# Pipelined linear, LoRA, grouped quantisation and adapter-selected residual layers

A Trainium2 kernel in raw Bass, and a series of changes to it. Each change is traced through the code, then its result is given.

The kernel passes eight batches through a linear layer with a LoRA term, a grouped quantisation, an adapter-selected linear layer and a low-rank layer, each with a residual. Steps 0 to 9 overlap three stages: step `s` runs layer 0 and quantisation for batch `s` (`stage_a`), layer 2 for batch `s - 1` (`stage_b`) and layer 3 for batch `s - 2` (`stage_c`). The activation engine writes rounded float32r "hi" parts, the vector engine or Pool subtracts to get the "lo" parts, and the tensor engine adds three products in PSUM. SP streams inputs, weights and results by DMA, and in the last steps `w0_hi`, `w0_lo`, `x_hi` and `x_lo` are reused for the last batch's layer 2. Every cross-engine order is an explicit counting semaphore, with most waits computed from the step number.

## The inputs

The reference program's inputs, by name, type and shape:

~~~text
x: float32 [8, 256, 1024]
itok_B_0_2: int32 [8]
condB_thresholds: float32 [8]
condB_deltas: float32 [8]
condB_zeropoints: float32 [8]
itok_B_3_7: int32 [8]
L0_cond_W: float32 [1024, 1024]
L0_cond_lora_A: float32 [5, 1024, 32]
L0_cond_lora_B_w: float32 [1024, 32]
L2_cond_weight: float32 [8, 1024, 1024]
L3_cond_A: float32 [8, 1024, 16]
L3_cond_B: float32 [8, 16, 1024]
~~~

## The kernel

This version passes the check below.

~~~python
from contextlib import ExitStack
import concourse.bass as bass
import numpy as np
from concourse import mybir
ALU = mybir.AluOpType
ACT = mybir.ActivationFunctionType
F32 = mybir.dt.float32
F32R = mybir.dt.float32r
BF16 = mybir.dt.bfloat16
I16 = mybir.dt.int16
I32 = mybir.dt.int32
P = 128
B, S, D = 8, 256, 1024
T = D // P
BW = T * S
UW = BW // 2
CW = BW // 4
QUAD = 32
R0 = 32
R3 = 16
G = 8
TOP_LEVEL = 63.0
ROUND = 12582912.0
CANDS = 3
MASKS = 3
K_SPLIT = 2
K_WHOLE = T - K_SPLIT
STEEP = 2.0 ** 40
BELOW_ONE = 1.0 - 2.0 ** -24
POOL_GROUPS = (1, 2, 3, 4, 5, 6, 7)
def build(nc, x, labels, adapters, thresholds, deltas, zeropoints, w0, a0, b0, w2, b3, a3, out):
    with ExitStack() as ctx:
        def sb(name, shape, dt):
            return ctx.enter_context(nc.sbuf_tensor(name, shape, dt))
        def ps(name, shape):
            return ctx.enter_context(nc.psum_tensor(name, shape, F32))
        def sem(name):
            return ctx.enter_context(nc.semaphore(name))
        w0_hi = sb("w0_hi", [P, T, T * P], F32R)
        w0_lo = sb("w0_lo", [P, T, T * P], F32R)
        w2_sb = sb("w2_sb", [P, T, T * P], F32)
        w2_hi = sb("w2_hi", [P, 2, 2, K_SPLIT * P], F32R)
        w2_lo = sb("w2_lo", [P, 2, 2, K_SPLIT * P], F32R)
        x2_hi = sb("x2_hi", [P, K_SPLIT * S], F32R)
        x2_lo = sb("x2_lo", [P, K_SPLIT * S], F32R)
        x_raw = sb("x_raw", [P, BW], F32)
        x_hi = sb("x_hi", [P, 2, BW], F32R)
        x_lo = sb("x_lo", [P, 2, BW], F32R)
        a0_raw = sb("a0_raw", [P, T, R0], F32)
        a0_split = sb("a0_split", [P, T, 4, R0], F32R)
        b0_split = sb("b0_split", [P, D], F32R)
        low_split = sb("low_split", [P, S], F32R)
        magnitude = sb("magnitude", [P, UW], F32)
        cand = sb("cand", [P, CANDS, UW], F32)
        mask = sb("mask", [P, MASKS, UW], BF16)
        x2 = sb("x2", [P, 2, BW], F32)
        x3 = sb("x3", [P, BW], F32)
        result = sb("result", [P, 2, CW], F32)
        b3_raw = sb("b3_raw", [P, T, R3], F32)
        b3_wide = sb("b3_wide", [P, T, 4, QUAD], F32)
        a3_raw = sb("a3_raw", [P, D], F32)
        a3_split = sb("a3_split", [P, D], F32R)
        bx_split = sb("bx_split", [P, S], F32R)
        ident = sb("ident", [P, P], F32)
        zero = sb("zero", [P, 1], F32)
        table_warmup = sb("table_warmup", [P, 1], F32)
        thr = sb("thr", [P, G], F32)
        delta = sb("delta", [P, G], F32)
        zp = sb("zp", [P, G], F32)
        sorted_thr = sb("sorted_thr", [P, G], F32)
        thr_bias = sb("thr_bias", [P, G], F32)
        inv_delta = sb("inv_delta", [P, G], F32)
        top = sb("top", [P, G], F32)
        lower = sb("lower", [P, G], F32)
        upper = sb("upper", [P, G], F32)
        label_ids = sb("label_ids", [1, B], I32)
        adapter_ids = sb("adapter_ids", [1, B], I32)
        l0_ps = ps("l0_ps", [P, 2, UW])
        l2_ps = ps("l2_ps", [P, 2, CW])
        l3_ps = ps("l3_ps", [P, CW])
        bx_ps = ps("bx_ps", [P, CW])
        ids_loaded = sem("ids_loaded")
        params_loaded = sem("params_loaded")
        b0_loaded = sem("b0_loaded")
        w0_loaded = [sem(f"w0_loaded{o}") for o in range(T)]
        x_loaded = sem("x_loaded")
        a0_loaded = sem("a0_loaded")
        w2_loaded = [sem(f"w2_loaded{q}") for q in range(4)]
        b3_loaded = sem("b3_loaded")
        a3_loaded = sem("a3_loaded")
        out_stored = [sem(f"out_stored{q}") for q in range(4)]
        ident_zeroed = sem("ident_zeroed")
        ident_ready = sem("ident_ready")
        gaps_zeroed = sem("gaps_zeroed")
        param_step = sem("param_step")
        sp_waited = sem("sp_waited")
        dve_waited = sem("dve_waited")
        pool_waited = sem("pool_waited")
        diag_added = sem("diag_added")
        w0_hi_done = sem("w0_hi_done")
        w0_split_done = sem("w0_split_done")
        b0_hi_done = sem("b0_hi_done")
        b0_split_done = sem("b0_split_done")
        x_hi_done = sem("x_hi_done")
        x_split_done = sem("x_split_done")
        a0_hi_done = sem("a0_hi_done")
        a0_split_done = sem("a0_split_done")
        low_done = sem("low_done")
        low_hi_done = sem("low_hi_done")
        low_split_done = sem("low_split_done")
        l0_done = sem("l0_done")
        mag_done = sem("mag_done")
        rounded = sem("rounded")
        masked = sem("masked")
        scaled_dve = sem("scaled_dve")
        scaled_pool = sem("scaled_pool")
        clipped = sem("clipped")
        merged = sem("merged")
        zeroed = sem("zeroed")
        x2_done = sem("x2_done")
        l2_done = sem("l2_done")
        x3_done = sem("x3_done")
        x2_hi_done = sem("x2_hi_done")
        x2_split_done = sem("x2_split_done")
        w2_hi_done = sem("w2_hi_done")
        w2_split_done = sem("w2_split_done")
        last_x2_hi_done = sem("last_x2_hi_done")
        last_x2_split_done = sem("last_x2_split_done")
        last_w2_hi_done = sem("last_w2_hi_done")
        last_w2_split_done = sem("last_w2_split_done")
        b3_done = sem("b3_done")
        a3_hi_done = sem("a3_hi_done")
        a3_split_done = sem("a3_split_done")
        bx_done = sem("bx_done")
        bx_hi_done = sem("bx_hi_done")
        bx_split_done = sem("bx_split_done")
        l3_done = sem("l3_done")
        out_done = sem("out_done")
        pool_share = len(POOL_GROUPS)
        dve_share = G - pool_share
        def all_steps(engine, step):
            step(0, 0, True, False, False)
            step(1, 1, True, True, False)
            with engine.Fori(1, B // 2 - 1) as pair:
                s = pair * 2
                step(s, 0, True, True, True)
                step(s + 1, 1, True, True, True)
            step(B - 2, 0, True, True, True)
            step(B - 1, 1, True, True, True)
            step(B, 0, False, True, True)
            step(B + 1, 1, False, False, True)
        def first(s):
            return isinstance(s, int) and s == 0
        def has_next(s):
            return not (isinstance(s, int) and s >= B - 1)
        def w2_split_at(s):
            return ((0, 6), (1, 0)) if isinstance(s, int) and s == 1 else ((1, 2), (1, 4))
        def low_rank_at(s):
            if first(s):
                return 0, 6
            return (1, 4) if isinstance(s, int) and s == 1 else (1, 6)
        def l0_unit(s, half):
            if isinstance(s, int) and s == 1 and half == 1:
                return l2_ps[:, :, :].rearrange("p n w -> p (n w)")
            return l0_ps[:, half, :]
        def l2_bank(s, q):
            if isinstance(s, int) and s == 1:
                return l0_ps[:, 1, (q % 2) * CW:(q % 2 + 1) * CW]
            return l2_ps[:, q % 2, :]
        def l3_bank(s, q):
            if isinstance(s, int) and s >= B:
                return l0_ps[:, q // 2, (q % 2) * CW:(q % 2 + 1) * CW]
            return l3_ps[:, :]
        def result_chunk(s, parity, q):
            if isinstance(s, int) and s >= B:
                return x2[:, parity, q * CW:(q + 1) * CW]
            return result[:, q % 2, :]
        block = ctx.enter_context(nc.Block())
        @block.sync
        def _(sp):
            def load_x(n):
                sp.dma_start(x_raw[:, :], x[bass.ds(n, 1)].rearrange("b p w -> p (b w)")).then_inc(x_loaded, 16)
            def load_a0(n):
                label = sp.value_load(label_ids[0:1, bass.ds(n, 1)], min_val=0, max_val=a0.shape[0] - 1)
                sp.dma_start(a0_raw[:, :, :].rearrange("p k r -> p (k r)"),
                             a0[bass.ds(label, 1)].rearrange("l p w -> p (l w)")).then_inc(a0_loaded, 16)
            for q in range(4):
                sp.sem_inc(out_stored[q], 1)
            load_x(0)
            sp.dma_start(w2_sb[:, 0, :], w0[0]).then_inc(w0_loaded[0], 16)
            sp.dma_start(label_ids[:, :], labels.rearrange("(a n) -> a n", a=1)).then_inc(ids_loaded, 16)
            sp.dma_start(adapter_ids[:, :], adapters.rearrange("(a n) -> a n", a=1)).then_inc(ids_loaded, 16)
            sp.dma_start(w2_sb[:, 1, :], w0[1]).then_inc(w0_loaded[1], 16)
            sp.wait_ge(ids_loaded, 2 * 16)
            load_a0(0)
            for q in range(4):
                sp.dma_start(a3_raw[q * QUAD:(q + 1) * QUAD, :], b0).then_inc(b0_loaded, 16)
            sp.dma_start(w2_sb[:, 2, :], w0[2]).then_inc(w0_loaded[2], 16)
            for dst, src in ((thr, thresholds), (delta, deltas), (zp, zeropoints)):
                sp.dma_start(dst[:, :], src.rearrange("(a n) -> a n", a=1).to_broadcast([P, G]))\
                  .then_inc(params_loaded, 16)
            for o in range(3, T):
                sp.dma_start(w2_sb[:, o, :], w0[o]).then_inc(w0_loaded[o], 16)
            sp.wait_ge(x_split_done, 1)
            load_x(1)
            sp.wait_ge(a0_split_done, 1)
            load_a0(1)
            def step(s, parity, stage_a, stage_b, stage_c):
                if stage_a and not first(s) and has_next(s):
                    sp.wait_ge(x_split_done, s + 1)
                    sp.sem_inc(sp_waited, 1)
                    load_x(s + 1)
                    sp.wait_ge(a0_split_done, s + 1)
                    sp.sem_inc(sp_waited, 1)
                    load_a0(s + 1)
                if stage_b:
                    adapter = sp.value_load(adapter_ids[0:1, bass.ds(s - 1, 1)], min_val=0, max_val=b3.shape[0] - 1)
                    if stage_c:
                        sp.wait_ge(b3_done, s - 1)
                        sp.sem_inc(sp_waited, 1)
                        sp.wait_ge(a3_split_done, (s - 1) * 2)
                        sp.sem_inc(sp_waited, 1)
                    else:
                        sp.wait_ge(gaps_zeroed, 2)
                    sp.dma_start(b3_raw[:, :, :].rearrange("p k r -> p (k r)"),
                                 b3[bass.ds(adapter, 1)].rearrange("l p w -> p (l w)")).then_inc(b3_loaded, 16)
                    for q in range(4):
                        sp.dma_start(a3_raw[q * QUAD:q * QUAD + R3, :],
                                     a3[bass.ds(adapter, 1)].rearrange("l r w -> r (l w)")).then_inc(a3_loaded, 16)
                if stage_a:
                    adapter = sp.value_load(adapter_ids[0:1, bass.ds(s, 1)], min_val=0, max_val=b3.shape[0] - 1)
                for q in range(4):
                    if stage_a:
                        if first(s):
                            sp.wait_ge(w0_split_done, 2 * q + 2)
                        else:
                            sp.wait_ge(l2_done, (s - 1) * 4 + (q + 1))
                            sp.sem_inc(sp_waited, 1)
                        sp.dma_start(w2_sb[:, 2 * q:2 * q + 2, :],
                                     w2[bass.ds(adapter, 1), q].rearrange("l p o w -> p (l o) w"))\
                          .then_inc(w2_loaded[q], 16)
                    if stage_c:
                        sp.wait_ge(out_done, (s - 2) * 4 + (q + 1))
                        sp.sem_inc(sp_waited, 1)
                        sp.dma_start(out[bass.ds(s - 2, 1), q].rearrange("b p w -> p (b w)"),
                                     result_chunk(s, parity, q)).then_inc(out_stored[q], 16)
            all_steps(sp, step)
            for q in range(4):
                sp.wait_ge(out_stored[q], 16 * B + 1)
        @block.gpsimd
        def _(pool):
            pool.memset(ident[:, :], 0.0).then_inc(ident_zeroed, 1)
            pool.wait_ge(ident_zeroed, 1)
            pool.affine_select(out=ident[:, :], in_=ident[:, :], compare_op=ALU.not_equal, fill=1.0,
                               base=0, pattern=[[-1, P]], channel_multiplier=1).then_inc(ident_ready, 1)
            pool.memset(zero[:, :], 0.0).then_inc(ident_ready, 1)
            pool.memset(b3_wide[:, :, :, :], 0.0).then_inc(gaps_zeroed, 1)
            pool.wait_ge(b0_split_done, 1)
            pool.memset(a3_raw[:, :], 0.0).then_inc(gaps_zeroed, 1)
            def rescale(s, half, stage_b):
                if stage_b and (half, 0) in w2_split_at(s):
                    split_w2(s, 3)
                for k in POOL_GROUPS:
                    c = cand[:, k % CANDS, :]
                    pool.wait_ge(rounded, (s * 2 + half) * G + (k + 1))
                    pool.sem_inc(pool_waited, 1)
                    pool.tensor_scalar(c, c, -ROUND, delta[:, k:k + 1], ALU.add, ALU.mult)\
                        .then_inc(scaled_pool, 1)
                    if stage_b and (half, k) in w2_split_at(s):
                        split_w2(s, 2 + w2_split_at(s).index((half, k)))
            def split_w2(s, q):
                pool.wait_ge(w2_hi_done, (s - 1) * 4 + (q + 1))
                pool.sem_inc(pool_waited, 1)
                pool.tensor_tensor(w2_lo[:, q % 2, :, :], w2_sb[:, 2 * q:2 * q + 2, K_WHOLE * P:],
                                   w2_hi[:, q % 2, :, :].bitcast(F32), ALU.subtract).then_inc(w2_split_done, 1)
            def step(s, parity, stage_a, stage_b, stage_c):
                if stage_a and stage_b:
                    split_w2(s, 0)
                    split_w2(s, 1)
                elif stage_b:
                    for o in range(2):
                        pool.wait_ge(last_w2_hi_done, o + 1)
                        pool.tensor_tensor(w0_lo[:, o, :], w2_sb[:, o, :], w0_hi[:, o, :].bitcast(F32), ALU.subtract)\
                            .then_inc(last_w2_split_done, 1)
                if stage_c:
                    pool.wait_ge(b3_loaded, (s - 1) * 16)
                    if not stage_b:
                        pool.wait_ge(bx_done, s - 2)
                    pool.sem_inc(pool_waited, 1)
                    pool.tensor_copy(b3_wide[:, :, :, 0:R3],
                                     b3_raw[:, :, :].unsqueeze(2).to_broadcast([P, T, 4, R3])).then_inc(b3_done, 1)
                    pool.wait_ge(a3_hi_done, s - 1)
                    pool.wait_ge(b3_done, s - 1)
                    for n, q in enumerate((1, 3)):
                        rows = slice(q * QUAD, q * QUAD + R3)
                        pool.tensor_tensor(a3_split[rows, :], a3_raw[rows, :],
                                           a3_split[rows, :].bitcast(F32), ALU.subtract)\
                            .then_inc(a3_split_done, 1)
                        pool.wait_ge(a3_split_done, (s - 2) * 2 + (n + 1))
                if stage_a:
                    rescale(s, 0, stage_b)
                    rescale(s, 1, stage_b)
            pool.wait_ge(params_loaded, 3 * 16)
            all_steps(pool, step)
        @block.scalar
        def _(act):
            def split_w0(o):
                act.wait_ge(diag_added, o + 1)
                act.activation(w0_hi[:, o, :], w2_sb[:, o, :], ACT.Copy).then_inc(w0_hi_done, 1)
            def split_batch(s, parity):
                act.wait_ge(x_loaded, (s + 1) * 16)
                act.activation(x_hi[:, parity, :], x_raw[:, :], ACT.Copy).then_inc(x_hi_done, 1)
                if first(s):
                    split_w0(0)
                act.wait_ge(a0_loaded, (s + 1) * 16)
                act.activation(a0_split[:, :, :, :], a0_raw[:, :, :].unsqueeze(2).to_broadcast([P, T, 4, R0]),
                               ACT.Copy).then_inc(a0_hi_done, 1)
            def low_rank_hi(s):
                act.wait_ge(low_done, s + 1)
                if not first(s):
                    act.wait_ge(l0_done, s * 2)
                act.activation(low_split[:, :], bx_ps[:, 0:S], ACT.Copy).then_inc(low_hi_done, 1)
            act.wait_ge(ident_ready, 2)
            act.activation(table_warmup[:, :], zero[:, :], ACT.Abs)
            split_batch(0, 0)
            for o in range(T):
                if o > 0:
                    split_w0(o)
                else:
                    act.wait_ge(b0_loaded, 4 * 16)
                    act.activation(b0_split[:, :], a3_raw[:, :], ACT.Copy, scale=0.5).then_inc(b0_hi_done, 1)
                if o == 1:
                    low_rank_hi(0)
            def split_bx(s):
                act.wait_ge(bx_done, s - 1)
                act.activation(bx_split[:, :], bx_ps[:, 0:S], ACT.Copy).then_inc(bx_hi_done, 1)
            def split_x2(s, parity):
                if not (isinstance(s, int) and s == 1):
                    act.wait_ge(l2_done, (s - 1) * 4)
                act.wait_ge(x2_done, s * 2)
                act.activation(x2_hi[:, :], x2[:, 1 - parity, K_WHOLE * S:], ACT.Copy).then_inc(x2_hi_done, 1)
            def split_w2(s, q):
                if not (isinstance(s, int) and s == 1 and q < 2):
                    act.wait_ge(l2_done, (s - 1) * 4 + (q - 1))
                act.wait_ge(w2_loaded[q], s * 16)
                act.activation(w2_hi[:, q % 2, :, :], w2_sb[:, 2 * q:2 * q + 2, K_WHOLE * P:], ACT.Copy)\
                   .then_inc(w2_hi_done, 1)
            def last_split_w2(o):
                act.wait_ge(w2_loaded[o // 2], 16 * B)
                act.activation(w0_hi[:, o, :], w2_sb[:, o, :], ACT.Copy).then_inc(last_w2_hi_done, 1)
            def quantise(s, half, parity, stage_b, stage_c):
                unit = s * 2 + half
                src = l0_unit(s, half)
                act.wait_ge(l0_done, 4 if isinstance(s, int) and s == 1 else unit + 1)
                if not (first(s) and half == 0):
                    act.wait_ge(masked, unit * G)
                act.activation(magnitude[:, :], src, ACT.Abs).then_inc(mag_done, 1)
                def candidate(k):
                    if k >= CANDS:
                        act.wait_ge(merged, unit * G + (k - CANDS + 1))
                    elif not (first(s) and half == 0):
                        act.wait_ge(merged, unit * G - (G - 1 - k) % CANDS)
                    act.activation(cand[:, k % CANDS, :], src, ACT.Identity, bias=ROUND,
                                   scale=inv_delta[:, k:k + 1]).then_inc(rounded, 1)
                def test(j):
                    if j >= MASKS:
                        act.wait_ge(merged, unit * G + (j - MASKS + 2))
                    elif not (first(s) and half == 0):
                        if j == 0:
                            act.wait_ge(merged, unit * G)
                        elif j == 1:
                            act.wait_ge(zeroed, unit)
                    act.activation(mask[:, j % MASKS, :], magnitude[:, :], ACT.Relu, bias=thr_bias[:, j:j + 1],
                                   scale=-STEEP * BELOW_ONE).then_inc(masked, 1)
                if stage_b and (half, 0) in w2_split_at(s):
                    split_w2(s, 3)
                candidate(0)
                candidate(1)
                if half == 0 and stage_b:
                    split_x2(s, parity)
                act.wait_ge(mag_done, unit + 1)
                for k in range(2, G):
                    test(k - 2)
                    candidate(k)
                    if k == 2 and half == 0 and stage_c:
                        split_bx(s)
                    if stage_b and (half, k) in w2_split_at(s):
                        split_w2(s, 2 + w2_split_at(s).index((half, k)))
                    if first(s) and half == 0 and k == 3:
                        split_batch(1, 1)
                    if (half, k) == low_rank_at(s) and has_next(s):
                        low_rank_hi(s + 1)
                test(G - 2)
                test(G - 1)
            def step(s, parity, stage_a, stage_b, stage_c):
                if stage_c:
                    act.wait_ge(a3_loaded, (s - 1) * 64)
                    if not stage_b:
                        act.wait_ge(l3_done, (s - 2) * 4)
                    else:
                        act.wait_ge(l2_done, (s - 1) * 4)
                    act.activation(a3_split[:, :], a3_raw[:, :], ACT.Copy).then_inc(a3_hi_done, 1)
                    if not stage_b:
                        split_bx(s)
                if stage_b and not stage_a:
                    act.wait_ge(l0_done, 2 * B)
                    for half in range(2):
                        cols = slice(half * UW, (half + 1) * UW)
                        last_split_w2(half)
                        act.wait_ge(x2_done, 2 * B - 1 + half)
                        act.activation(x_hi[:, 1 - parity, cols], x2[:, 1 - parity, cols], ACT.Copy)\
                           .then_inc(last_x2_hi_done, 1)
                    split_bx(s)
                    for o in range(2, T):
                        last_split_w2(o)
                if stage_a:
                    if stage_b:
                        split_w2(s, 0)
                        split_w2(s, 1)
                    quantise(s, 0, parity, stage_b, stage_c)
                    if not first(s) and has_next(s):
                        act.wait_ge(l0_done, s * 2)
                        split_batch(s + 1, 1 - parity)
                    quantise(s, 1, parity, stage_b, stage_c)
            act.wait_ge(param_step, 6)
            all_steps(act, step)
        @block.vector
        def _(dve):
            def split_batch(s, parity):
                dve.wait_ge(x_hi_done, s + 1)
                dve.tensor_tensor(x_lo[:, parity, :], x_raw[:, :], x_hi[:, parity, :].bitcast(F32),
                                  ALU.subtract).then_inc(x_split_done, 1)
                if first(s):
                    split_w0(0)
                dve.wait_ge(a0_hi_done, s + 1)
                dve.tensor_tensor(a0_split[:, :, 2, :], a0_raw[:, :, :], a0_split[:, :, 2, :].bitcast(F32),
                                  ALU.subtract).then_inc(a0_split_done, 1)
            def low_rank_lo(s):
                rows = slice(3 * QUAD, 4 * QUAD)
                dve.wait_ge(low_hi_done, s + 1)
                dve.tensor_tensor(low_split[rows, :], bx_ps[rows, 0:S], low_split[rows, :].bitcast(F32),
                                  ALU.subtract).then_inc(low_split_done, 1)
            dve.wait_ge(ident_ready, 2)
            def add_diag(o):
                dve.wait_ge(w0_loaded[o], 16)
                d = w2_sb[:, o, o * P:(o + 1) * P]
                dve.tensor_tensor(d, d, ident[:, :], ALU.add).then_inc(diag_added, 1)
            def split_w0(o):
                if o + 1 < T:
                    add_diag(o + 1)
                dve.wait_ge(w0_hi_done, o + 1)
                dve.tensor_tensor(w0_lo[:, o, :], w2_sb[:, o, :], w0_hi[:, o, :].bitcast(F32),
                                  ALU.subtract).then_inc(w0_split_done, 1)
            add_diag(0)
            split_batch(0, 0)
            for o in range(T):
                if o > 0:
                    split_w0(o)
                else:
                    rows = slice(QUAD, 2 * QUAD)
                    dve.wait_ge(b0_hi_done, 1)
                    dve.scalar_tensor_tensor(b0_split[rows, :], a3_raw[rows, :], 0.5,
                                             b0_split[rows, :].bitcast(F32), ALU.mult, ALU.subtract)\
                        .then_inc(b0_split_done, 1)
                if o == 1:
                    low_rank_lo(0)
            def split_w2(o):
                dve.wait_ge(last_w2_hi_done, o + 1)
                dve.tensor_tensor(w0_lo[:, o, :], w2_sb[:, o, :], w0_hi[:, o, :].bitcast(F32), ALU.subtract)\
                   .then_inc(last_w2_split_done, 1)
            def split_bx(s):
                rows = slice(2 * QUAD, 4 * QUAD)
                dve.wait_ge(bx_hi_done, s - 1)
                dve.tensor_tensor(bx_split[rows, :], bx_ps[rows, 0:S], bx_split[rows, :].bitcast(F32),
                                  ALU.subtract).then_inc(bx_split_done, 1)
            dve.wait_ge(params_loaded, 3 * 16)
            dve.max(sorted_thr[:, :], thr[:, :]).then_inc(param_step, 1)
            dve.reciprocal(inv_delta[:, :], delta[:, :]).then_inc(param_step, 1)
            dve.tensor_scalar(top[:, :], zp[:, :], -1.0, TOP_LEVEL, ALU.mult, ALU.add).then_inc(param_step, 1)
            dve.scalar_tensor_tensor(lower[:, :], zp[:, :], -1.0, delta[:, :], ALU.mult, ALU.mult)\
                .then_inc(param_step, 1)
            dve.wait_ge(param_step, 3)
            dve.tensor_tensor(upper[:, :], top[:, :], delta[:, :], ALU.mult).then_inc(param_step, 1)
            dve.tensor_scalar(thr_bias[:, :], sorted_thr[:, :], STEEP, 1e-30, ALU.mult, ALU.add)\
                .then_inc(param_step, 1)
            dve.wait_ge(param_step, 6)
            def finish_chunk(s, parity, q, stage_c):
                cols = slice(q * CW, (q + 1) * CW)
                if stage_c:
                    if not (isinstance(s, int) and s >= B):
                        if q < 2:
                            dve.wait_ge(out_stored[q + 2], (s - 2) * 16 + 1)
                        else:
                            dve.wait_ge(out_stored[q - 2], (s - 1) * 16 + 1)
                    dve.wait_ge(l3_done, (s - 2) * 4 + (q + 1))
                    dve.tensor_tensor(result_chunk(s, parity, q), l3_bank(s, q), x3[:, cols], ALU.add)\
                       .then_inc(out_done, 1)
            def drain_chunk(s, parity, q, stage_b, stage_c):
                cols = slice(q * CW, (q + 1) * CW)
                if stage_b:
                    if stage_c:
                        dve.wait_ge(out_done, (s - 2) * 4 + (q + 1))
                    dve.wait_ge(l2_done, (s - 1) * 4 + (q + 1))
                    dve.tensor_tensor(x3[:, cols], l2_bank(s, q), x2[:, 1 - parity, cols],
                                      ALU.add).then_inc(x3_done, 1)
            def split_x2(s, parity):
                dve.wait_ge(x2_hi_done, s)
                dve.tensor_tensor(x2_lo[:, :], x2[:, 1 - parity, K_WHOLE * S:], x2_hi[:, :].bitcast(F32),
                                  ALU.subtract).then_inc(x2_split_done, 1)
            def quantise(s, half, parity, stage_b, stage_c):
                unit = s * 2 + half
                y = x2[:, parity, half * UW:(half + 1) * UW]
                def scale(k):
                    if k not in POOL_GROUPS:
                        c = cand[:, k % CANDS, :]
                        dve.wait_ge(rounded, unit * G + (k + 1))
                        dve.tensor_scalar(c, c, -ROUND, delta[:, k:k + 1], ALU.add, ALU.mult)\
                            .then_inc(scaled_dve, 1)
                def clip(k):
                    c = cand[:, k % CANDS, :]
                    before = sum(1 for n in POOL_GROUPS if n < k)
                    if k in POOL_GROUPS:
                        dve.wait_ge(scaled_pool, unit * pool_share + (before + 1))
                    else:
                        dve.wait_ge(scaled_dve, unit * dve_share + (k - before + 1))
                    if k == 0:
                        dve.tensor_scalar(y, c, lower[:, k:k + 1], upper[:, k:k + 1], ALU.max, ALU.min)\
                            .then_inc(merged, 1)
                    else:
                        dve.tensor_scalar(c, c, lower[:, k:k + 1], upper[:, k:k + 1], ALU.max, ALU.min)\
                            .then_inc(clipped, 1)
                def merge(k):
                    dve.wait_ge(masked, unit * G + k)
                    dve.wait_ge(clipped, unit * (G - 1) + k)
                    dve.sem_inc(dve_waited, 1)
                    dve.copy_predicated(y, mask[:, (k - 1) % MASKS, :].bitcast(I16), cand[:, k % CANDS, :])\
                        .then_inc(merged, 1)
                drain_at = ((0, G), (1, 3), (1, 5), (1, G)) if stage_c else ((0, 6), (0, G), (1, 2), (1, 5))
                finish_at = ((0, 5), (0, G), (1, 3), (1, 5))
                def chunks_after(k):
                    for q in range(4):
                        if drain_at[q] == (half, k):
                            drain_chunk(s, parity, q, stage_b, stage_c)
                        if finish_at[q] == (half, k):
                            finish_chunk(s, parity, q, stage_c)
                if not (isinstance(s, int) and s < 2):
                    dve.wait_ge(x3_done, (s - 1) * 4)
                scale(0)
                scale(1)
                clip(0)
                clip(1)
                if half == 0 and stage_b:
                    split_x2(s, parity)
                for k in range(2, G):
                    scale(k)
                    dve.wait_ge(merged, unit * G + (k - 1))
                    merge(k - 1)
                    clip(k)
                    if k == 3 and half == 0 and stage_c:
                        split_bx(s)
                    chunks_after(k)
                    if first(s) and half == 0 and k == 3:
                        split_batch(1, 1)
                    if (half, k) == low_rank_at(s) and has_next(s):
                        low_rank_lo(s + 1)
                dve.wait_ge(merged, unit * G + (G - 1))
                merge(G - 1)
                chunks_after(G)
                dve.wait_ge(masked, unit * G + G)
                dve.wait_ge(merged, unit * G + G)
                dve.sem_inc(dve_waited, 1)
                dve.copy_predicated(y, mask[:, (G - 1) % MASKS, :].bitcast(I16), zero[:, :].to_broadcast([P, UW]))\
                    .then_inc(zeroed, 1)
                dve.wait_ge(zeroed, unit + 1)
                dve.tensor_tensor(y, l0_unit(s, half), y, ALU.add).then_inc(x2_done, 1)
            def step(s, parity, stage_a, stage_b, stage_c):
                if stage_a:
                    quantise(s, 0, parity, stage_b, stage_c)
                    if not first(s) and has_next(s):
                        split_batch(s + 1, 1 - parity)
                    quantise(s, 1, parity, stage_b, stage_c)
                else:
                    if stage_b:
                        for half in range(2):
                            cols = slice(half * UW, (half + 1) * UW)
                            dve.wait_ge(last_x2_hi_done, half + 1)
                            dve.tensor_tensor(x_lo[:, 1 - parity, cols], x2[:, 1 - parity, cols],
                                              x_hi[:, 1 - parity, cols].bitcast(F32), ALU.subtract)\
                               .then_inc(last_x2_split_done, 1)
                    split_bx(s)
                    if stage_b:
                        split_w2(2)
                        split_w2(3)
                    for q in range(4):
                        finish_chunk(s, parity, q, stage_c)
                    drain_chunk(s, parity, 0, stage_b, stage_c)
                    for q in range(1, 4):
                        if stage_b and q < 3:
                            split_w2(2 * q + 2)
                            split_w2(2 * q + 3)
                        drain_chunk(s, parity, q, stage_b, stage_c)
            all_steps(dve, step)
        @block.tensor
        def _(pe):
            def layer0(s, parity, half, tiles):
                for i in tiles:
                    o = half * (T // 2) + i
                    dst = l0_unit(s, half)[:, i * S:(i + 1) * S]
                    if i == 0 and not first(s) and not (isinstance(s, int) and s == 1 and half == 1):
                        pe.wait_ge(x2_done, s * 2 + (half - 1))
                    if first(s):
                        pe.wait_ge(w0_hi_done, o + 1)
                        if i == 0:
                            pe.wait_ge(x_hi_done, 1)
                    start = True
                    for w, v in ((w0_hi, x_hi), (w0_hi, x_lo), (w0_lo, x_hi)):
                        if first(s) and w is w0_lo:
                            pe.wait_ge(w0_split_done, o + 1)
                        if first(s) and o == 0 and v is x_lo:
                            pe.wait_ge(x_split_done, 1)
                        for k in range(T):
                            nc.tensor.matmul(dst, w[:, o, k * P:(k + 1) * P], v[:, parity, k * S:(k + 1) * S],
                                             start=start, stop=False)
                            start = False
                    if first(s) and o == 0:
                        low_rank0(0, 0)
                    if i == 0:
                        pe.wait_ge(low_split_done, s + 1)
                        if first(s):
                            pe.wait_ge(b0_split_done, 1)
                    last = nc.tensor.matmul(dst, b0_split[:, o * P:(o + 1) * P], low_split[:, :],
                                            start=False, stop=True)
                if i == T // 2 - 1:
                    last.then_inc(l0_done, 1)
            def low_rank0(s, parity):
                pe.wait_ge(x_split_done, s + 1)
                pe.wait_ge(a0_split_done, s + 1)
                for v in (x_hi, x_lo):
                    for k in range(T):
                        last = nc.tensor.matmul(bx_ps[:, 0:S], a0_split[:, k, :, :].rearrange("p q r -> p (q r)"),
                                                v[:, parity, k * S:(k + 1) * S],
                                                start=(v is x_hi and k == 0), stop=(v is x_lo and k == T - 1))
                last.then_inc(low_done, 1)
            def low_rank3(s, parity):
                pe.wait_ge(b3_done, s - 1)
                for k in range(T):
                    if k % 2 == 0:
                        pe.wait_ge(x3_done, (s - 2) * 4 + (k // 2 + 1))
                    last = nc.tensor.matmul(bx_ps[:, 0:S], b3_wide[:, k, :, :].rearrange("p q r -> p (q r)"),
                                            x3[:, k * S:(k + 1) * S], start=(k == 0), stop=(k == T - 1))
                last.then_inc(bx_done, 1)
            def layer3(s, q, shared_bank):
                if q == 0:
                    pe.wait_ge(bx_split_done, s - 1)
                    pe.wait_ge(a3_split_done, (s - 1) * 2)
                if shared_bank:
                    pe.wait_ge(out_done, (s - 2) * 4 + q)
                for i in range(2):
                    o = 2 * q + i
                    last = nc.tensor.matmul(l3_bank(s, q)[:, i * S:(i + 1) * S], a3_split[:, o * P:(o + 1) * P],
                                            bx_split[:, :], start=True, stop=True)
                last.then_inc(l3_done, 1)
            def last_layer2(parity, dst, o):
                for w, v, v_done in ((w0_hi, x_hi, last_x2_hi_done), (w0_lo, x_hi, last_x2_hi_done),
                                     (w0_hi, x_lo, last_x2_split_done)):
                    pe.wait_ge(last_w2_split_done if w is w0_lo else last_w2_hi_done, o + 1)
                    for k in range(T):
                        if o == 0 and k % (T // 2) == 0:
                            pe.wait_ge(v_done, k // (T // 2) + 1)
                        last = nc.tensor.matmul(dst, w[:, o, k * P:(k + 1) * P], v[:, 1 - parity, k * S:(k + 1) * S],
                                                start=(v is x_hi and w is w0_hi and k == 0),
                                                stop=(v is x_lo and k == T - 1))
                return last
            def layer2(s, parity, q):
                pe.wait_ge(w2_loaded[q], s * 16)
                if q == 0:
                    pe.wait_ge(x2_done, s * 2)
                if not (isinstance(s, int) and s == 1 and q < 2):
                    pe.wait_ge(x3_done, (s - 1) * 4 + (q - 1))
                for i in range(2):
                    o = 2 * q + i
                    dst = l2_bank(s, q)[:, i * S:(i + 1) * S]
                    if isinstance(s, int) and s == B:
                        last = last_layer2(parity, dst, o)
                        continue
                    for k in range(K_WHOLE):
                        nc.tensor.matmul(dst, w2_sb[:, o, k * P:(k + 1) * P], x2[:, 1 - parity, k * S:(k + 1) * S],
                                         start=(k == 0), stop=False)
                    if i == 0:
                        pe.wait_ge(w2_split_done, (s - 1) * 4 + (q + 1))
                        if q == 0:
                            pe.wait_ge(x2_split_done, s)
                    for w, v in ((w2_hi, x2_hi), (w2_lo, x2_hi), (w2_hi, x2_lo)):
                        for k in range(K_SPLIT):
                            last = nc.tensor.matmul(dst, w[:, q % 2, i, k * P:(k + 1) * P], v[:, k * S:(k + 1) * S],
                                                    start=False, stop=(v is x2_lo and k == K_SPLIT - 1))
                last.then_inc(l2_done, 1)
            def step(s, parity, stage_a, stage_b, stage_c):
                if isinstance(s, int) and s == 1:
                    layer0(s, parity, 1, range(4))
                if stage_a:
                    layer0(s, parity, 0, range(4))
                if stage_c:
                    low_rank3(s, parity)
                if stage_a and not (isinstance(s, int) and s == 1):
                    layer0(s, parity, 1, range(4))
                if stage_a:
                    for q in range(4):
                        if q == 3 and has_next(s):
                            low_rank0(s + 1, 1 - parity)
                        if stage_c:
                            layer3(s, q, q > 0)
                        if stage_b:
                            layer2(s, parity, q)
                else:
                    if stage_b:
                        layer2(s, parity, 0)
                    for q in range(4):
                        layer3(s, q, False)
                    if stage_b:
                        for q in range(1, 4):
                            layer2(s, parity, q)
            all_steps(pe, step)
def kernel(x, itok_B_0_2, condB_thresholds, condB_deltas, condB_zeropoints, itok_B_3_7, L0_cond_W,
           L0_cond_lora_A, L0_cond_lora_B_w, L2_cond_weight, L3_cond_A, L3_cond_B):
    import concourse.bacc as bacc
    from concourse.bass_utils import run_bass_kernel_spmd
    def tiles_of_weights(w):
        w = np.asarray(w)
        lead = w.shape[:-2]
        n = len(lead)
        w = w.reshape(*lead, T, P, T, P)
        return np.ascontiguousarray(w.transpose(*range(n), n, n + 3, n + 2, n + 1)).reshape(*lead, T, P, T * P)
    x = np.asarray(x)
    arrays = {
        "x": x.reshape(B, S, T, P).transpose(0, 3, 2, 1).reshape(B, P, BW),
        "labels": np.asarray(itok_B_0_2),
        "adapters": np.asarray(itok_B_3_7),
        "thresholds": np.asarray(condB_thresholds),
        "deltas": np.asarray(condB_deltas),
        "zeropoints": np.asarray(condB_zeropoints),
        "w0": tiles_of_weights(L0_cond_W),
        "a0": np.asarray(L0_cond_lora_A).reshape(-1, T, P, R0).transpose(0, 2, 1, 3).reshape(-1, P, T * R0),
        "b0": np.asarray(L0_cond_lora_B_w).T,
        "w2": tiles_of_weights(L2_cond_weight).reshape(-1, 4, 2, P, T * P).transpose(0, 1, 3, 2, 4),
        "b3": np.asarray(L3_cond_B).reshape(-1, R3, T, P).transpose(0, 3, 2, 1).reshape(-1, P, T * R3),
        "a3": np.asarray(L3_cond_A).transpose(0, 2, 1),
    }
    arrays = {name: np.ascontiguousarray(a) for name, a in arrays.items()}
    nc = bacc.Bacc("TRN2", target_bir_lowering=False, num_devices=1, dynamic_dma_scratch_size=1024)
    args = [nc.dram_tensor(name, a.shape, mybir.dt.from_np(a.dtype), kind="ExternalInput").ap()
            for name, a in arrays.items()]
    out = nc.dram_tensor("out", (B, 4, P, CW), F32, kind="ExternalOutput").ap()
    build(nc, *args, out)
    got = run_bass_kernel_spmd(nc, [arrays], core_ids=[0]).results[0]["out"]
    return np.ascontiguousarray(got.reshape(B, 4, P, 2, S).transpose(0, 4, 1, 3, 2)).reshape(B, S, D)
~~~

## The check

Each version is built for the chip and then run in the instruction-level simulator with its race detector on. The run must end, and the outputs must be finite and agree with the reference within bounds. A version can fail by a data race (a PSUM bank conflict among them), a semaphore race, a deadlock, NaN or inf, wrong values, a read of memory that it has not written, or a refusal by the build. The simulator fills memory that was never written with NaN and refuses most reads of bytes that still belong to an earlier tile.

## Change 1, to the kernel above

~~~diff
--- before.py
+++ after.py
@@ -127,6 +127,7 @@
         last_x2_hi_done = sem("last_x2_hi_done")
         last_x2_split_done = sem("last_x2_split_done")
         last_w2_hi_done = sem("last_w2_hi_done")
+        last_w2_split_pool = sem("last_w2_split_pool")
         last_w2_split_done = sem("last_w2_split_done")
         b3_done = sem("b3_done")
         a3_hi_done = sem("a3_hi_done")
@@ -277,11 +278,6 @@
                 if stage_a and stage_b:
                     split_w2(s, 0)
                     split_w2(s, 1)
-                elif stage_b:
-                    for o in range(2):
-                        pool.wait_ge(last_w2_hi_done, o + 1)
-                        pool.tensor_tensor(w0_lo[:, o, :], w2_sb[:, o, :], w0_hi[:, o, :].bitcast(F32), ALU.subtract)\
-                            .then_inc(last_w2_split_done, 1)
                 if stage_c:
                     pool.wait_ge(b3_loaded, (s - 1) * 16)
                     if not stage_b:
@@ -289,8 +285,15 @@
                     pool.sem_inc(pool_waited, 1)
                     pool.tensor_copy(b3_wide[:, :, :, 0:R3],
                                      b3_raw[:, :, :].unsqueeze(2).to_broadcast([P, T, 4, R3])).then_inc(b3_done, 1)
+                    if not stage_a and stage_b:
+                        for o in range(2):
+                            pool.wait_ge(last_w2_hi_done, o + 1)
+                            pool.tensor_tensor(w0_lo[:, o, :], w2_sb[:, o, :], w0_hi[:, o, :].bitcast(F32), ALU.subtract)\
+                                .then_inc(last_w2_split_pool, 1)
                     pool.wait_ge(a3_hi_done, s - 1)
                     pool.wait_ge(b3_done, s - 1)
+                    if not stage_a:
+                        pool.wait_ge(last_w2_split_pool, 2)
                     for n, q in enumerate((1, 3)):
                         rows = slice(q * QUAD, q * QUAD + R3)
                         pool.tensor_tensor(a3_split[rows, :], a3_raw[rows, :],
@@ -386,7 +389,7 @@
                         split_bx(s)
                     if stage_b and (half, k) in w2_split_at(s):
                         split_w2(s, 2 + w2_split_at(s).index((half, k)))
-                    if first(s) and half == 0 and k == 3:
+                    if first(s) and half == 0 and k == 2:
                         split_batch(1, 1)
                     if (half, k) == low_rank_at(s) and has_next(s):
                         low_rank_hi(s + 1)
@@ -559,7 +562,7 @@
                     if k == 3 and half == 0 and stage_c:
                         split_bx(s)
                     chunks_after(k)
-                    if first(s) and half == 0 and k == 3:
+                    if first(s) and half == 0 and k == 2:
                         split_batch(1, 1)
                     if (half, k) == low_rank_at(s) and has_next(s):
                         low_rank_lo(s + 1)
@@ -660,14 +663,15 @@
                     last = nc.tensor.matmul(l3_bank(s, q)[:, i * S:(i + 1) * S], a3_split[:, o * P:(o + 1) * P],
                                             bx_split[:, :], start=True, stop=True)
                 last.then_inc(l3_done, 1)
-            def last_layer2(parity, dst, o):
-                for w, v, v_done in ((w0_hi, x_hi, last_x2_hi_done), (w0_lo, x_hi, last_x2_hi_done),
-                                     (w0_hi, x_lo, last_x2_split_done)):
-                    pe.wait_ge(last_w2_split_done if w is w0_lo else last_w2_hi_done, o + 1)
+            def layer2_split(s, parity, q, i):
+                o = 2 * q + i
+                if o == 2:
+                    pe.wait_ge(last_x2_split_done, 1)
+                pe.wait_ge(last_w2_split_done, o - 1)
+                for w, v in ((w0_hi, x_hi), (w0_lo, x_hi), (w0_hi, x_lo)):
                     for k in range(T):
-                        if o == 0 and k % (T // 2) == 0:
-                            pe.wait_ge(v_done, k // (T // 2) + 1)
-                        last = nc.tensor.matmul(dst, w[:, o, k * P:(k + 1) * P], v[:, 1 - parity, k * S:(k + 1) * S],
+                        last = nc.tensor.matmul(l2_bank(s, q)[:, i * S:(i + 1) * S], w[:, o, k * P:(k + 1) * P],
+                                                v[:, 1 - parity, k * S:(k + 1) * S],
                                                 start=(v is x_hi and w is w0_hi and k == 0),
                                                 stop=(v is x_lo and k == T - 1))
                 return last
@@ -679,13 +683,17 @@
                     pe.wait_ge(x3_done, (s - 1) * 4 + (q - 1))
                 for i in range(2):
                     o = 2 * q + i
+                    if isinstance(s, int) and s == B and q > 0:
+                        last = layer2_split(s, parity, q, i)
+                        continue
                     dst = l2_bank(s, q)[:, i * S:(i + 1) * S]
-                    if isinstance(s, int) and s == B:
-                        last = last_layer2(parity, dst, o)
+                    whole = T if isinstance(s, int) and s == B else K_WHOLE
+                    for k in range(whole):
+                        last = nc.tensor.matmul(dst, w2_sb[:, o, k * P:(k + 1) * P],
+                                                x2[:, 1 - parity, k * S:(k + 1) * S],
+                                                start=(k == 0), stop=(k == T - 1))
+                    if whole == T:
                         continue
-                    for k in range(K_WHOLE):
-                        nc.tensor.matmul(dst, w2_sb[:, o, k * P:(k + 1) * P], x2[:, 1 - parity, k * S:(k + 1) * S],
-                                         start=(k == 0), stop=False)
                     if i == 0:
                         pe.wait_ge(w2_split_done, (s - 1) * 4 + (q + 1))
                         if q == 0:
~~~

The change gives Pool's two last-step splits their own semaphore and a later place, moves `split_batch(1, 1)` to `k == 2`, and computes the last batch's chunk 0 in `layer2` directly from `w2_sb` and `x2`. Two things are to be checked: whether the two waits in `layer2_split` cover every half of `x_hi` and `x_lo` it reads, and whether Pool's moved splits close no circular wait.

In step 8 the vector engine increments `last_x2_split_done` once per half of `x_lo`, then runs `split_bx(s)` and `split_w2(2)`. The wait for 1 at `o == 2` alone covers one half. The other wait, `pe.wait_ge(last_w2_split_done, o - 1)`, now counts vector splits only, tiles 2 to 7 in order. The Trainium skill's PSUM page calls VectorE's queue strict FIFO, with updates firing on completion, so count 1 stands behind both halves. Those waited for `last_x2_hi_done` 1 and 2, so `x_hi` is whole too.

Pool copies `b3_wide`, taking `b3_done` to 7, then waits for `last_w2_hi_done` 1 and 2. Activation posts both before its `split_bx(s)`, needing `l0_done` 16 and `x2_done` 15 from step 7. Neither needs this step's `a3_split_done`, so no circle closes. The copy overwrites what step 7's `low_rank3` read; that precedes `l0_done` 16, on which the `rounded` counts Pool already awaited rest.

Chunk 0 waits for `w2_loaded[0]` 128 and `x2_done` 16. At `k == 2`, activation issues `test(0)` and `candidate(2)` before its split, all that `merge(1)` and `clip(2)` still need from it.

Verdict: it passes the check.

Result: the version passed the check.

## Change 2, on top of change 1

~~~diff
--- before.py
+++ after.py
@@ -25,6 +25,7 @@
 MASKS = 3
 K_SPLIT = 2
 K_WHOLE = T - K_SPLIT
+SPLIT_1_AFTER = 4
 STEEP = 2.0 ** 40
 BELOW_ONE = 1.0 - 2.0 ** -24
 POOL_GROUPS = (1, 2, 3, 4, 5, 6, 7)
@@ -285,15 +286,8 @@
                     pool.sem_inc(pool_waited, 1)
                     pool.tensor_copy(b3_wide[:, :, :, 0:R3],
                                      b3_raw[:, :, :].unsqueeze(2).to_broadcast([P, T, 4, R3])).then_inc(b3_done, 1)
-                    if not stage_a and stage_b:
-                        for o in range(2):
-                            pool.wait_ge(last_w2_hi_done, o + 1)
-                            pool.tensor_tensor(w0_lo[:, o, :], w2_sb[:, o, :], w0_hi[:, o, :].bitcast(F32), ALU.subtract)\
-                                .then_inc(last_w2_split_pool, 1)
                     pool.wait_ge(a3_hi_done, s - 1)
                     pool.wait_ge(b3_done, s - 1)
-                    if not stage_a:
-                        pool.wait_ge(last_w2_split_pool, 2)
                     for n, q in enumerate((1, 3)):
                         rows = slice(q * QUAD, q * QUAD + R3)
                         pool.tensor_tensor(a3_split[rows, :], a3_raw[rows, :],
@@ -334,6 +328,8 @@
                     act.activation(b0_split[:, :], a3_raw[:, :], ACT.Copy, scale=0.5).then_inc(b0_hi_done, 1)
                 if o == 1:
                     low_rank_hi(0)
+                if o == SPLIT_1_AFTER:
+                    split_batch(1, 1)
             def split_bx(s):
                 act.wait_ge(bx_done, s - 1)
                 act.activation(bx_split[:, :], bx_ps[:, 0:S], ACT.Copy).then_inc(bx_hi_done, 1)
@@ -348,9 +344,6 @@
                 act.wait_ge(w2_loaded[q], s * 16)
                 act.activation(w2_hi[:, q % 2, :, :], w2_sb[:, 2 * q:2 * q + 2, K_WHOLE * P:], ACT.Copy)\
                    .then_inc(w2_hi_done, 1)
-            def last_split_w2(o):
-                act.wait_ge(w2_loaded[o // 2], 16 * B)
-                act.activation(w0_hi[:, o, :], w2_sb[:, o, :], ACT.Copy).then_inc(last_w2_hi_done, 1)
             def quantise(s, half, parity, stage_b, stage_c):
                 unit = s * 2 + half
                 src = l0_unit(s, half)
@@ -389,8 +382,6 @@
                         split_bx(s)
                     if stage_b and (half, k) in w2_split_at(s):
                         split_w2(s, 2 + w2_split_at(s).index((half, k)))
-                    if first(s) and half == 0 and k == 2:
-                        split_batch(1, 1)
                     if (half, k) == low_rank_at(s) and has_next(s):
                         low_rank_hi(s + 1)
                 test(G - 2)
@@ -403,19 +394,15 @@
                     else:
                         act.wait_ge(l2_done, (s - 1) * 4)
                     act.activation(a3_split[:, :], a3_raw[:, :], ACT.Copy).then_inc(a3_hi_done, 1)
-                    if not stage_b:
+                    if not stage_a:
                         split_bx(s)
                 if stage_b and not stage_a:
                     act.wait_ge(l0_done, 2 * B)
-                    for half in range(2):
-                        cols = slice(half * UW, (half + 1) * UW)
-                        last_split_w2(half)
-                        act.wait_ge(x2_done, 2 * B - 1 + half)
-                        act.activation(x_hi[:, 1 - parity, cols], x2[:, 1 - parity, cols], ACT.Copy)\
-                           .then_inc(last_x2_hi_done, 1)
-                    split_bx(s)
+                    act.wait_ge(x2_done, 2 * B)
+                    act.activation(x_hi[:, 1 - parity, :], x2[:, 1 - parity, :], ACT.Copy).then_inc(last_x2_hi_done, 1)
                     for o in range(2, T):
-                        last_split_w2(o)
+                        act.wait_ge(w2_loaded[o // 2], 16 * B)
+                        act.activation(w0_hi[:, o, :], w2_sb[:, o, :], ACT.Copy).then_inc(last_w2_hi_done, 1)
                 if stage_a:
                     if stage_b:
                         split_w2(s, 0)
@@ -467,8 +454,10 @@
                         .then_inc(b0_split_done, 1)
                 if o == 1:
                     low_rank_lo(0)
+                if o == SPLIT_1_AFTER:
+                    split_batch(1, 1)
             def split_w2(o):
-                dve.wait_ge(last_w2_hi_done, o + 1)
+                dve.wait_ge(last_w2_hi_done, o - 1)
                 dve.tensor_tensor(w0_lo[:, o, :], w2_sb[:, o, :], w0_hi[:, o, :].bitcast(F32), ALU.subtract)\
                    .then_inc(last_w2_split_done, 1)
             def split_bx(s):
@@ -562,8 +551,6 @@
                     if k == 3 and half == 0 and stage_c:
                         split_bx(s)
                     chunks_after(k)
-                    if first(s) and half == 0 and k == 2:
-                        split_batch(1, 1)
                     if (half, k) == low_rank_at(s) and has_next(s):
                         low_rank_lo(s + 1)
                 dve.wait_ge(merged, unit * G + (G - 1))
@@ -583,15 +570,11 @@
                         split_batch(s + 1, 1 - parity)
                     quantise(s, 1, parity, stage_b, stage_c)
                 else:
-                    if stage_b:
-                        for half in range(2):
-                            cols = slice(half * UW, (half + 1) * UW)
-                            dve.wait_ge(last_x2_hi_done, half + 1)
-                            dve.tensor_tensor(x_lo[:, 1 - parity, cols], x2[:, 1 - parity, cols],
-                                              x_hi[:, 1 - parity, cols].bitcast(F32), ALU.subtract)\
-                               .then_inc(last_x2_split_done, 1)
                     split_bx(s)
                     if stage_b:
+                        dve.wait_ge(last_x2_hi_done, 1)
+                        dve.tensor_tensor(x_lo[:, 1 - parity, :], x2[:, 1 - parity, :],
+                                          x_hi[:, 1 - parity, :].bitcast(F32), ALU.subtract).then_inc(last_x2_split_done, 1)
                         split_w2(2)
                         split_w2(3)
                     for q in range(4):
~~~

The change moves `split_batch(1, 1)` into the start-up loops, drops the last-step splits of weight tiles 0 and 1, and splits the last `x2` in one piece. Two things are to be checked: whether `a0_split` is overwritten for batch 1 only after `low_rank0(0, 0)` has read it, and whether the `o - 1` wait on `last_w2_hi_done` in `split_w2` matches the activation engine's increments.

Activation's start-up loop runs `low_rank_hi(0)` at `o == 1`, which waits for `low_done` 1, posted by the last matmul of `low_rank0(0, 0)`. `split_batch(1, 1)` follows at `o == 4`, so its copy into `a0_split` comes after every batch 0 read. The vector engine's subtraction waits for `a0_hi_done` 2 behind that copy. The awaited `x_loaded` 32 and `a0_loaded` 32 depend on `x_split_done` 1 and `a0_split_done` 1, which `split_batch(0, 0)` posts, so start-up does not block.

In step 8 activation increments `last_w2_hi_done` for `o` in `range(2, T)`, so tile `o` is increment `o - 1`, the count `split_w2` awaits. `layer2_split` runs for tiles 2 to 7 and uses the same numbering on `last_w2_split_done`. `last_x2_hi_done` and `last_x2_split_done` each rise once for all columns, and their waits ask for 1.

Activation's `split_bx(s)` now precedes the `x_hi` copy. It needs `bx_done` 7, hence `b3_done` 7, which Pool posts before waiting for `a3_hi_done`. It overwrites `bx_split` after `l2_done` 28, behind step 7's `layer3`.

Verdict: it passes the check.

Result: the version passed the check.

## Change 3, to the kernel above

~~~diff
--- before.py
+++ after.py
@@ -127,6 +127,7 @@
         last_x2_hi_done = sem("last_x2_hi_done")
         last_x2_split_done = sem("last_x2_split_done")
         last_w2_hi_done = sem("last_w2_hi_done")
+        last_w2_split_pool = sem("last_w2_split_pool")
         last_w2_split_done = sem("last_w2_split_done")
         b3_done = sem("b3_done")
         a3_hi_done = sem("a3_hi_done")
@@ -277,11 +278,6 @@
                 if stage_a and stage_b:
                     split_w2(s, 0)
                     split_w2(s, 1)
-                elif stage_b:
-                    for o in range(2):
-                        pool.wait_ge(last_w2_hi_done, o + 1)
-                        pool.tensor_tensor(w0_lo[:, o, :], w2_sb[:, o, :], w0_hi[:, o, :].bitcast(F32), ALU.subtract)\
-                            .then_inc(last_w2_split_done, 1)
                 if stage_c:
                     pool.wait_ge(b3_loaded, (s - 1) * 16)
                     if not stage_b:
@@ -289,8 +285,15 @@
                     pool.sem_inc(pool_waited, 1)
                     pool.tensor_copy(b3_wide[:, :, :, 0:R3],
                                      b3_raw[:, :, :].unsqueeze(2).to_broadcast([P, T, 4, R3])).then_inc(b3_done, 1)
+                    if not stage_a and stage_b:
+                        for o in range(2):
+                            pool.wait_ge(last_w2_hi_done, o + 1)
+                            pool.tensor_tensor(w0_lo[:, o, :], w2_sb[:, o, :], w0_hi[:, o, :].bitcast(F32), ALU.subtract)\
+                                .then_inc(last_w2_split_pool, 1)
                     pool.wait_ge(a3_hi_done, s - 1)
                     pool.wait_ge(b3_done, s - 1)
+                    if not stage_a:
+                        pool.wait_ge(last_w2_split_pool, 2)
                     for n, q in enumerate((1, 3)):
                         rows = slice(q * QUAD, q * QUAD + R3)
                         pool.tensor_tensor(a3_split[rows, :], a3_raw[rows, :],
@@ -663,7 +666,12 @@
             def last_layer2(parity, dst, o):
                 for w, v, v_done in ((w0_hi, x_hi, last_x2_hi_done), (w0_lo, x_hi, last_x2_hi_done),
                                      (w0_hi, x_lo, last_x2_split_done)):
-                    pe.wait_ge(last_w2_split_done if w is w0_lo else last_w2_hi_done, o + 1)
+                    if w is w0_hi:
+                        pe.wait_ge(last_w2_hi_done, o + 1)
+                    elif o < 2:
+                        pe.wait_ge(last_w2_split_pool, o + 1)
+                    else:
+                        pe.wait_ge(last_w2_split_done, o - 1)
                     for k in range(T):
                         if o == 0 and k % (T // 2) == 0:
                             pe.wait_ge(v_done, k // (T // 2) + 1)
~~~

The change moves Pool's last-step splits of weight tiles 0 and 1 behind the `b3_wide` copy and counts them on a new semaphore, `last_w2_split_pool`. Two things are to be checked: whether the waits in `last_layer2` match, for each `o`, the increments Pool and the vector engine make, and whether Pool's new order leaves no circular wait through `b3_done`, `last_w2_hi_done` and `a3_split_done`.

In step 8 Pool increments `last_w2_split_pool` for `o` 0, then 1, so tile `o` is count `o + 1`, as the first new wait asks. The vector engine calls `split_w2` for 2 and 3, then 4 and 5, then 6 and 7; these alone now increment `last_w2_split_done`, so tile `o` is count `o - 1`. Activation still increments `last_w2_hi_done` for all eight tiles, so `o + 1` stays right for `w0_hi`.

Pool waits for `b3_loaded` 112, copies `b3_wide` and posts `b3_done` 7. It then needs `last_w2_hi_done` 1 and 2, which activation posts before its `split_bx(s)`, after `l0_done` 16, `w2_loaded[0]` 128 and `x2_done` 15, all supplied through step 7. `a3_hi_done` 7 is posted earlier still. Only then come `a3_split_done` 13 and 14, which nothing in that chain needs, so no circle closes.

The copy now precedes the `last_w2_hi_done` waits. Step 7's `low_rank3` read `b3_wide` before `l0_done` 16, and activation awaited 16 before the half 1 `rounded` counts that Pool's `rescale` consumed. The copy stays ordered.

Verdict: it passes the check.

Result: the version passed the check.

## Change 4, on top of change 2

~~~diff
--- before.py
+++ after.py
@@ -128,7 +128,6 @@
         last_x2_hi_done = sem("last_x2_hi_done")
         last_x2_split_done = sem("last_x2_split_done")
         last_w2_hi_done = sem("last_w2_hi_done")
-        last_w2_split_pool = sem("last_w2_split_pool")
         last_w2_split_done = sem("last_w2_split_done")
         b3_done = sem("b3_done")
         a3_hi_done = sem("a3_hi_done")
@@ -203,10 +202,11 @@
                   .then_inc(params_loaded, 16)
             for o in range(3, T):
                 sp.dma_start(w2_sb[:, o, :], w0[o]).then_inc(w0_loaded[o], 16)
-            sp.wait_ge(x_split_done, 1)
-            load_x(1)
-            sp.wait_ge(a0_split_done, 1)
-            load_a0(1)
+                if o == SPLIT_1_AFTER:
+                    sp.wait_ge(x_split_done, 1)
+                    load_x(1)
+                    sp.wait_ge(a0_split_done, 1)
+                    load_a0(1)
             def step(s, parity, stage_a, stage_b, stage_c):
                 if stage_a and not first(s) and has_next(s):
                     sp.wait_ge(x_split_done, s + 1)
@@ -551,6 +551,8 @@
                     if k == 3 and half == 0 and stage_c:
                         split_bx(s)
                     chunks_after(k)
+                    if first(s) and half == 0 and k == 2:
+                        split_batch(1, 1)
                     if (half, k) == low_rank_at(s) and has_next(s):
                         low_rank_lo(s + 1)
                 dve.wait_ge(merged, unit * G + (G - 1))
@@ -570,11 +572,15 @@
                         split_batch(s + 1, 1 - parity)
                     quantise(s, 1, parity, stage_b, stage_c)
                 else:
+                    if stage_b:
+                        for half in range(2):
+                            cols = slice(half * UW, (half + 1) * UW)
+                            dve.wait_ge(last_x2_hi_done, half + 1)
+                            dve.tensor_tensor(x_lo[:, 1 - parity, cols], x2[:, 1 - parity, cols],
+                                              x_hi[:, 1 - parity, cols].bitcast(F32), ALU.subtract)\
+                               .then_inc(last_x2_split_done, 1)
                     split_bx(s)
                     if stage_b:
-                        dve.wait_ge(last_x2_hi_done, 1)
-                        dve.tensor_tensor(x_lo[:, 1 - parity, :], x2[:, 1 - parity, :],
-                                          x_hi[:, 1 - parity, :].bitcast(F32), ALU.subtract).then_inc(last_x2_split_done, 1)
                         split_w2(2)
                         split_w2(3)
                     for q in range(4):
~~~

The change issues batch 1's loads after that of `w0[4]`, deletes `last_w2_split_pool`, and on the vector engine adds `split_batch(1, 1)` at `k == 2` and splits the last `x_lo` by halves. Two things are to be checked: whether `last_x2_hi_done` reaches `half + 1` for both halves, and whether `x_split_done` and `a0_split_done` advance exactly once per batch.

Activation in step 8 copies all of `x_hi[:, 1 - parity, :]` in one instruction, the only one with `.then_inc(last_x2_hi_done, 1)`. The vector engine now waits for `half + 1`, that is 1 and then 2. The count stays at 1, so half 1 would wait forever. This fault sits in step 8, and another is met long before it.

The version it starts from already calls `split_batch(1, 1)` on the vector engine at `o == SPLIT_1_AFTER`, taking `x_split_done` and `a0_split_done` to 2. The added call at `k == 2` of step 0 runs batch 1 a second time and takes both to 3.

SP's step 0 waits for at most `w0_split_done` 8, and its step 1 waits for `x_split_done` 2. Both are posted before the vector engine enters `quantise`. SP may then issue `load_x(2)`, which rewrites `x_raw` and takes `x_loaded` to 48. The added subtraction reads `x_raw` after its wait for `x_hi_done` 2, which rests on `x_loaded` 32. Nothing orders that read against the new load, so they race.

Verdict: it fails with a data race.

Result: the version failed with a data race.

~~~text
RaceCondition: Single-core race (core 0)
READ(x_raw) without proper synchronization with prior op WRITE(x_raw) that updates x_loaded to 48, but this READ only waited on x_loaded >= 32. The prior op is SDMA packets on HWDGE queue of SP (qSPDynamicHW) engines 0,1,2,3,4,5,6,7,8,9,10,11,12,13,14,15 (#25 on engine 0).
Prior Instruction I-141 :  SP DMACopy out=[dt.float32@x_raw_set:[[2048, 128], [1, 2048]]] in=[dt.float32@x_set+524288:[[2048, 128], [1, 2048]]] queue=qSPDynamicHW mode=Copy oob_is_err=True cce_op=AluOpType.bypass single_packet=False ant_dge_precooked=True  update:S[x_loaded]+=16
[cut]
~~~
